# A change to a kernel

A Trainium2 kernel in Tile for eight cores. Each change is traced through the code before it is run; then its result is given, and at the end why.

## The inputs

From the reference program:

~~~python
kernel_name = 'mk_recurrent_d2_jaxref_r8_94a98e'
~~~

The reference program's inputs, by name, type and shape, before any split over the cores:

~~~text
L0_attn_x: bfloat16 [8, 512, 128]
L0_attn_Wq: bfloat16 [128, 128]
L0_attn_Wk: bfloat16 [128, 128]
L0_attn_Wv: bfloat16 [128, 128]
L0_attn_Wo: bfloat16 [128, 128]
L0_ffn_gate_w: bfloat16 [8, 128]
L0_ffn_expert_w: bfloat16 [8, 128, 128]
L1_attn_Wq: bfloat16 [128, 128]
L1_attn_bq: bfloat16 [128]
L1_attn_Wk: bfloat16 [128, 128]
L1_attn_bk: bfloat16 [128]
L1_attn_Wv: bfloat16 [128, 128]
L1_attn_bv: bfloat16 [128]
L1_attn_Wo: bfloat16 [128, 128]
L1_attn_bo: bfloat16 [128]
L1_attn_slopes: bfloat16 [16]
L1_ffn_Wg: bfloat16 [128, 8]
L1_ffn_W1: bfloat16 [8, 128, 256]
L1_ffn_W2: bfloat16 [8, 256, 128]
~~~

## The kernel

This version passes the check below. Lines that stand in the diff are not repeated here, as marked.

~~~python
import numpy as np
import concourse.bass as bass
from concourse import mybir
from concourse.kernels.custom_comms.mesh import tile_mesh_allgather_device
F = mybir.ActivationFunctionType
A = mybir.AluOpType
X = mybir.AxisListType.X
f32 = mybir.dt.float32
f16 = mybir.dt.float16
bf16 = mybir.dt.bfloat16
T = 4
SC = float(1.0 / np.sqrt(8.0))
NEG = -60000.0
def input_shard_spec():
    return {"L0_attn_x": (("core_a", "core_b", "hbm"), None, None)}
def _consts():
    QH = np.zeros((128, 4, 128), np.float32)
    QL, KH, KL = QH.copy(), QH.copy(), QH.copy()
    for g in range(4):
        for i in range(4):
            for r in range(8):
                s = 8 * (4 * g + i) + r
                QH[s, g, 32 * i + r] = 1
                QH[s, g, 32 * i + 8 + r] = 1
                QL[s, g, 32 * i + 16 + r] = 1
                KH[s, g, 32 * i + r] = 1
                KL[s, g, 32 * i + 8 + r] = 1
                KH[s, g, 32 * i + 16 + r] = 1
    ident = np.eye(128, dtype=np.float32)
    i32 = np.tile(np.eye(32, dtype=np.float32), (4, 1))
    MK = np.zeros((32, 4, 128), np.float32)
    MT = np.zeros((32, 4, 128), np.float32)
    n = np.arange(128)
    for c in range(4):
        for p in range(32):
            MT[p, c] = np.where(n > 32 * c + p, NEG, 0)
            MK[p, c] = np.where(32 * c + p > n, NEG, 0)
    perm = np.zeros((128, 128), np.float32)
    perm[n ^ 1, n] = 1
    a16 = np.concatenate([ident, perm], 1).astype(np.float16)
    b16 = np.concatenate([m.reshape(128, 512) for m in (KH, KL, QH, QL)], 1).astype(np.float16)
    c16 = np.concatenate([i32, np.tile(MK.reshape(32, 512), (4, 1)), np.tile(MT.reshape(32, 512), (4, 1))], 1).astype(np.float16)
    inv = 10000.0 ** (-np.arange(4) * 2.0 / 8)
    ang = np.arange(512)[None, :] * np.tile(np.repeat(inv, 2), 16)[:, None]
    sgn = np.tile(np.array([-1.0, 1.0]), 64)[:, None]
    sel2 = np.zeros((128, 36), np.float32)
    for i in range(4):
        for r in range(8):
            sel2[32 * i + r, 8 * i + r] = 1
            sel2[32 * i + 8 + r, 8 * i + r] = 1
        sel2[32 * i + 16, 32 + i] = 1
    pref = np.tile(np.arange(8, 0, -1, dtype=np.float32), (128, 4))
    p32 = np.arange(128) % 32
    onesc = np.stack([p32 == 26, p32 == 27, p32 == 24, p32 == 25], 1).astype(np.float32)
    pos = (((p32 == 24) | (p32 == 25))[:, None] * np.arange(512)[None, :]).astype(np.float32)
    a32 = np.concatenate([ident, onesc], 1).astype(np.float32)
    b32 = np.concatenate([np.cos(ang), sgn * np.sin(ang)], 1).astype(np.float32)
    c32 = np.concatenate([sel2, pref, pos], 1).astype(np.float32)
    return a16, b16, c16, a32, b32, c32
def kernel(tc, ins, outs):
    nc = tc.nc
    pe, dve, act, pool, sp = nc.tensor, nc.vector, nc.scalar, nc.gpsimd, nc.sync
    cs = _consts()
    dc = [nc.inline_tensor(m, name=f"own_const{k}") for k, m in enumerate(cs)]
    from collections import deque
    from contextlib import ExitStack
    with ExitStack() as es:
        cp = es.enter_context(tc.sbuf_pool(name="const", bufs=1))
        wk = es.enter_context(tc.sbuf_pool(name="work", bufs=3))
        pp = es.enter_context(tc.sbuf_pool(name="probs", bufs=12))
        psS = es.enter_context(tc.psum_pool(name="psS", bufs=3))
        psT = es.enter_context(tc.psum_pool(name="psT", bufs=3))
        psH = es.enter_context(tc.psum_pool(name="psH", bufs=1))
# ... lines 74 to 83 stand in the diff
                    sl = [(k, c + j) for j in range(n)]
                    if all(stamp[x] is not None for x in sl):
# ... lines 86 to 107 stand in the diff
        a16, b16, c16, a32, b32, c32 = ct
        wraw = [cp.tile([128, 4, 128], bf16, name=f"wraw{L}") for L in range(2)]
        sp.dma_start(out=x[:, 0, :], in_=xv[:, 0, :])
        act.dma_start(out=a16[:], in_=dc[0][:])
        sp.dma_start(out=wraw[0][:, 1, :], in_=ins["L0_attn_Wk"][:, :])
        act.dma_start(out=wraw[0][:, 0, :], in_=ins["L0_attn_Wq"][:, :])
        sp.dma_start(out=a32[:], in_=dc[3][:])
        act.dma_start(out=b32[:], in_=dc[4][:])
        sp.dma_start(out=wraw[0][:, 2, :], in_=ins["L0_attn_Wv"][:, :])
        sp.dma_start(out=b16[:], in_=dc[1][:])
        sp.dma_start(out=x[:, 1:4, :], in_=xv[:, 1:4, :])
        sp.dma_start(out=c16[:], in_=dc[2][:])
        sp.dma_start(out=wraw[0][:, 3, :], in_=ins["L0_attn_Wo"][:, :])
        ident32 = a32[:, 0:128]
        onesc = a32[:, 128:132]
        sel2 = c32[:, 0:36]
        sel2h = cp.tile([128, 36], f16, name="sel2h")
        pref = c32[:, 36:68].rearrange("p (t e) -> p t e", e=8)
        pos = c32[:, 68:580]
        cosT = b32[:, 0:512]
        sinT = b32[:, 512:1024]
        ident16 = a16[:, 0:128]
        perm16 = a16[:, 128:256]
        KH, KL, QH, QL = [b16[:, 512 * k:512 * k + 512].rearrange("p (g n) -> p g n", g=4) for k in range(4)]
        i32 = c16[:, 0:32]
        MT = c16[:, 544:1056].rearrange("p (c n) -> p c n", c=4)
        MK = c16[:, 32:544].rearrange("p (c n) -> p c n", c=4)
        sp.dma_start(out=c32[:], in_=dc[5][:])
        gw = cp.tile([8, 128], bf16, name="gw")
        sp.dma_start(out=gw[:], in_=ins["L0_ffn_gate_w"][:, :])
        ewraw = cp.tile([128, 8, 128], bf16, name="ewraw")
        sp.dma_start(out=ewraw[:], in_=ins["L0_ffn_expert_w"].rearrange("e f h -> f e h"))
        for k, n in enumerate(("Wq", "Wk", "Wv", "Wo")):
            sp.dma_start(out=wraw[1][:, k, :], in_=ins[f"L1_attn_{n}"][:, :])
        bx = cp.tile([128, 3, 4], bf16, name="bx")
        dve.memset(bx[:], 0.0)
        bor = cp.tile([128, 128], bf16, name="bor")
        dve.memset(bor[:], 0.0)
        sp.dma_start(out=bor[0:1, :], in_=ins["L1_attn_bo"][None, :])
        bvc = cp.tile([128, 1], bf16, name="bvc")
        sp.dma_start(out=bvc[:], in_=ins["L1_attn_bv"][:, None])
        for k, n in enumerate(("bq", "bk")):
            v = ins[f"L1_attn_{n}"].rearrange("(g b r) -> b r g", g=4, b=4)
            for b in range(4):
                sp.dma_start(out=bx[32 * b:32 * b + 8, k, :], in_=v[b])
        sv = ins["L1_attn_slopes"].rearrange("(g b) -> b g", g=4)
        for b in range(4):
            sp.dma_start(out=bx[32 * b + 24:32 * b + 26, 2, :], in_=sv[b].unsqueeze(0).to_broadcast([2, 4]))
        wg = cp.tile([128, 8], bf16, name="wg")
        sp.dma_start(out=wg[:], in_=ins["L1_ffn_Wg"][:, :])
        W1 = cp.tile([128, 8, 256], bf16, name="W1")
        sp.dma_start(out=W1[:], in_=ins["L1_ffn_W1"].rearrange("e d f -> d e f"))
        W2 = cp.tile([128, 8, 2, 128], bf16, name="W2")
        sp.dma_start(out=W2[:], in_=ins["L1_ffn_W2"].rearrange("e (c p) d -> p e c d", p=128))
        act.preload_act_table(F.Exp)
        mhalf = cp.tile([128, 1], f32, name="mhalf")
        dve.memset(mhalf[:], -0.5)
        st8 = {}
        for L in range(2):
            st8[L] = dict(
                hi=cp.tile([128, T, 128], f16, name=f"xnhi{L}"),
                lo=cp.tile([128, T, 128], f16, name=f"xnlo{L}"),
                Qa=cp.tile([128, 4, 512], f16, name=f"Qa{L}"),
                Ka=cp.tile([128, 4, 512], f16, name=f"Ka{L}"),
                VA=cp.tile([128, T, 16, 32], f16, name=f"VA{L}"),
                g2=cp.tile([128, T, 128], f32, name=f"g2{L}"),
                CB=cp.tile([128, 32, 128], f16, name=f"CB{L}"),
                XM=cp.tile([128, 8, T, 128], f16, name=f"XM{L}"),
                cd=dr.tile([32, 128], f16, name=f"cd{L}"),
            )
        s0, s1 = st8[0], st8[1]
        x1 = cp.tile([128, T, 128], f32, name="x1")
        x2 = cp.tile([128, T, 128], bf16, name="x2")
        HC = cp.tile([128, 16, 512], f16, name="HC")
        wT = [cp.tile([128, 5, 128], bf16, name=f"wT{L}") for L in range(2)]
# ... lines 183 to 215 stand in the diff
                slh = cp.tile([128, 4], f16, name="slh")
                pool.tensor_copy(slh[:], sl32[:])
                pool.tensor_tensor(out=sl32[:], in0=sl32[:], in1=slh[:], op=A.subtract)
                pool.tensor_scalar(out=sl32[:], in0=sl32[:], scalar1=onesc[:, 3:4], scalar2=None, op0=A.mult)
                sh = cp.tile([128, 4], f32, name="sh")
# ... lines 221 to 245 stand in the diff
            dve.bn_stats(out=st[:], in_=xin)
            mv = wk.tile([128, 2], f32, name="mv")
            dve.bn_aggr(out=mv[:], in_=st[:])
            ve = wk.tile([128, 1], f32, name="ve")
# ... lines 250 to 335 stand in the diff
        def st_ops(n):
            L, t, half = units[n // 8]
            gl, b = n % 8 // 4, n % 4
            Ka, Q2 = st8[L]["Ka"], Q2s[n // 8]
            g = half * 2 + gl
            nj = t + 1 if L == 0 else T
            rg = slice(32 * b, 32 * b + 32)
            ST = psT.tile([128, 512], f32, tag="T", name="ST")
            ops, masks = [], []
            for j in range(nj):
                ops.append((ST[:, j * 128:(j + 1) * 128], Ka[rg, g, j * 128:(j + 1) * 128], Q2[rg, gl, :], True, not (L == 0 and j == t), b))
            if L == 0:
                for c in range(4):
                    masks.append((ST[:, t * 128 + 32 * c:t * 128 + 32 * c + 32], MT[rg, c, :], i32[rg, :], False, c == 3, b))
            return ST, nj * 128, ops, masks
        def s_ops(i):
            L, t, half = units[i // 8]
            gl, b = i % 8 // 4, i % 4
            if i % 8 == 0:
                Ms[i // 8] = Mt[i // 8 % NM]
            W = (t + 1) * 128 if L == 0 else 512
            g = half * 2 + gl
            rg = slice(32 * b, 32 * b + 32)
            S = psS.tile([128, 512], f32, tag="S", name="S")
            ops = [(S[:, :W], st8[L]["Qa"][rg, g, t * 128:t * 128 + 128], st8[L]["Ka"][rg, g, 0:W], True, L == 1, b)]
            masks = []
            if L == 0:
# ... lines 363 to 368 stand in the diff
            for k in range(max(len(sts), len(ss))):
                a = sts[k] if k < len(sts) else (None, 0, [], [])
                b = ss[k] if k < len(ss) else (None, 0, [], [])
                seq = a[2][:1] + b[2] + a[2][1:]
                for c in range(4):
# ... lines 374 to 417 stand in the diff
            dve.tensor_tensor(
# ... lines 419 to 440 stand in the diff
                dve.tensor_tensor(out=s[:], in0=ps, in1=cbias[:], op=A.add)
                dve.tensor_tensor(out=s[:], in0=s[:], in1=g2, op=A.mult)
                dve.tensor_tensor(out=x2[:, t, :], in0=s[:], in1=x1[:, t, :], op=A.add)
# ... lines 444 to 451 stand in the diff
            dve.tensor_reduce(out=mx[:, :n], in_=gs, axis=X, op=A.max)
            eq = wk.tile([128, T, 8], f32, name="eq")
            dve.tensor_tensor(out=eq[:, :n], in0=gs, in1=bc(mx[:, :n]), op=A.is_equal)
            dve.tensor_tensor(out=eq[:, :n], in0=eq[:, :n], in1=pref[:, :n], op=A.mult)
            m2 = wk.tile([128, T], f32, name="m2")
            dve.tensor_reduce(out=m2[:, :n], in_=eq[:, :n], axis=X, op=A.max)
# ... lines 458 to 546 stand in the diff
            w2 = wk.tile([128, T], f32, name="w2")
            dve.tensor_tensor(out=w2[:, :n], in0=ee[:, :n], in1=w1[:, :n], op=A.mult)
            cc = wk.tile([128, T, 8], f32, name="cc")
# ... lines 550 to 710 stand in the diff
~~~

## The check

Each version is built for the chip and then run in the instruction-level simulator with its race detector on. The run must end, and the outputs must be finite and agree with the reference within bounds. A version can fail by a data race, a semaphore race, a deadlock, NaN or inf, wrong values, a read of memory that it has not written, or a refusal by the build. The simulator fills memory that was never written with NaN and refuses most reads of bytes that still belong to an earlier tile. Tile gives a tile its slot at its first write; tiles of one tag take their slots in the order in which the code first writes them, while other ready work may be reordered; a deadlock over slots is found when the kernel is built.

## Change 1, to the kernel above

~~~diff
--- before.py
+++ after.py
@@ -74,10 +74,20 @@
         dr = es.enter_context(tc.tile_pool(name="dr", bufs=1, space=bass.MemoryType.DRAM))
         def mm(out, lhsT, rhs, start, stop, **kw):
             return pe.matmul(out, lhsT, rhs, start=start, stop=stop, skip_group_check=True, **kw)
+        V = {"PE": 0.0, "ACT": 0.0, "DVE": 0.0, "Pool": 0.0}
+        HOP = 0.22
+        def use(e, cost, *deps):
+            V[e] = max([V[e]] + [d + HOP for d in deps]) + cost
+            return V[e]
+        def A_(n, *deps):
+            return use("ACT", 0.055 + 0.00083 * n, *deps)
+        def D_(n, *deps):
+            return use("DVE", 0.07 + 0.00104 * n, *deps)
+        def P_(k, *deps):
+            return use("PE", 0.107 * k, *deps)
         HB = [psH.tile([128, 4, 128], f32, name=f"HB{k}") for k in range(2)]
-        stamp = {(k, c): 8 * 0 + c for k in range(2) for c in range(4)}
-        clock = [100]
-        def grab(n=1):
+        stamp = {(k, c): 0.0 for k in range(2) for c in range(4)}
+        def peek(n):
             best = None
             for k in range(2):
                 for c in range(0, 4, n):
@@ -86,22 +96,17 @@
                         age = max(stamp[x] for x in sl)
                         if best is None or age < best[0]:
                             best = (age, sl)
-            if best is None:
-                return None
+            return best
+        def grab(n):
+            best = peek(n)
             for x in best[1]:
                 stamp[x] = None
             k, c = best[1][0]
+            V["PE"] = max(V["PE"], best[0] + HOP)
             return HB[k][:, c:c + n, :].rearrange("p c n -> p (c n)"), best[1]
-        def alloc(n=1):
-            while True:
-                r = grab(n)
-                if r is not None:
-                    return r
-                yield
-        def free(h):
-            clock[0] += 1
+        def free(h, t):
             for x in h:
-                stamp[x] = clock[0]
+                stamp[x] = t
         x = cp.tile([128, T, 128], bf16, name="x")
         xv = ins["L0_attn_x"][0].rearrange("(t p) d -> p t d", p=128)
         ct = [cp.tile(list(m.shape), f32 if k >= 3 else f16, name=f"cst{k}") for k, m in enumerate(cs)]
@@ -183,33 +188,35 @@
         woT = [cp.tile([128, 128], f32 if L == 0 else bf16, name=f"woT{L}") for L in range(2)]
         wx = cp.tile([128, 2, 16, 32], bf16, name="wx")
         QB = cp.tile([128, 4], f32, name="QB")
-        KC = cp.tile([128, 4, 512], f32, name="KC")
+        kb = cp.tile([128, 4], f32, name="kb")
         cbias = cp.tile([128, 128], f32, name="cbias")
         NM = 4
         Mt = [cp.tile([128, 4, 32], f16, name=f"Mt{k}") for k in range(NM)]
         for k in range(NM):
             dve.memset(Mt[k][:], 0.0)
         mi = [0]
-        def weights(L):
+        def weights(L, t0):
             for k, dst in ((1, 0), (0, 2)):
-                ps, h = yield from alloc(2)
+                ps, h = yield (2, t0)
                 mm(ps[:, 0:128], wraw[L][:, k, :], ident16, True, True)
                 if L == 0:
                     mm(ps[:, 128:256], wraw[L][:, k, :], perm16, True, True)
-                yield
+                p = P_(2 - L)
                 if L == 0:
                     act.copy(wT[0][:, dst:dst + 2, :], ps.rearrange("p (k n) -> p k n", k=2))
                 else:
                     act.copy(wx[:, dst // 2, :, 0:8], ps[:, 0:128].rearrange("p (h r) -> p h r", r=8))
-                free(h)
-            ps, h = yield from alloc(2)
+                r = A_(256 >> L, p)
+                free(h, r)
+            done[f"wqk{L}"] = r
+            ps, h = yield (2, t0)
             mm(ps[:, 0:128], wraw[L][:, 2, :], ident16, True, True)
             mm(ps[:, 128:256], wraw[L][:, 3, :], ident16, True, True)
-            yield
+            p = P_(2)
             act.copy(wT[L][:, 4, :], ps[:, 0:128])
             act.mul(woT[L][:], ps[:, 128:256], 0.5)
-            free(h)
-            yield
+            r = A_(300, p)
+            free(h, r)
             if L == 1:
                 sl32 = cp.tile([128, 4], f32, name="sl32")
                 pool.tensor_scalar(out=sl32[:], in0=bx[:, 2, :], scalar1=float(np.sqrt(8.0)), scalar2=None, op0=A.mult)
@@ -221,25 +228,20 @@
                 pool.tensor_scalar(out=sh[:], in0=slh[:], scalar1=onesc[:, 2:3], scalar2=None, op0=A.mult)
                 pool.tensor_tensor(out=QB[:], in0=sh[:], in1=sl32[:], op=A.add)
                 pool.tensor_tensor(out=QB[:], in0=QB[:], in1=bx[:, 0, :], op=A.add)
-                kb = cp.tile([128, 4], f32, name="kb")
                 pool.tensor_tensor(out=kb[:].rearrange("p (a c) -> p a c", c=2), in0=bx[:, 1, :].rearrange("p (a c) -> p a c", c=2), in1=onesc[:, 0:2].unsqueeze(1).to_broadcast([128, 2, 2]), op=A.add)
-                for g in range(4):
-                    for t in range(T):
-                        pool.tensor_scalar(out=KC[:, g, t * 128:(t + 1) * 128], in0=pos[:, t * 128:(t + 1) * 128], scalar1=kb[:, g:g + 1], scalar2=None, op0=A.add)
-                        if t % 2:
-                            yield
                 bvB = cp.tile([128, 128], bf16, name="bvB")
                 pool.tensor_copy(bvB[:], bvc[:].to_broadcast([128, 128]))
                 hal = cp.tile([128, 128], bf16, name="hal")
                 pool.memset(hal[:], 0.5)
-                yield
-                ps, h = yield from alloc()
+                q = use("Pool", 2.5)
+                ps, h = yield (1, max(q, r))
                 mm(ps, bvB[:], woT[1][:], True, False)
                 mm(ps, hal[:], bor[:], False, True)
-                yield
                 dve.tensor_copy(cbias[:], ps)
-                free(h)
-        def ln_T(L, t):
+                r = D_(128, P_(2))
+                free(h, r)
+            return r
+        def ln_T(L, t, t0):
             xin = (x if L == 0 else x1)[:, t, :]
             s = st8[L]
             st = wk.tile([128, 6], f32, name="st")
@@ -250,86 +252,100 @@
             dve.tensor_scalar(out=ve[:], in0=mv[:, 1:2], scalar1=1e-5, scalar2=None, op0=A.add)
             rs = wk.tile([128, 1], f32, name="rs")
             pool.tensor_tensor(out=rs[:], in0=ve[:], in1=mhalf[:], op=A.pow)
-            yield
+            r = use("DVE", 0.45, t0 - HOP)
+            r = use("Pool", 0.5, r)
             xn = wk.tile([128, 128], f32, name="xn")
             dve.tensor_scalar(out=xn[:], in0=xin, scalar1=mv[:, 0:1], scalar2=rs[:], op0=A.subtract, op1=A.mult)
-            yield
-            ps, h = yield from alloc()
+            r = max(V["DVE"], r + HOP) + 0.25
+            V["DVE"] += 0.25
+            ps, h = yield (1, r)
             pe.transpose(ps, xn[:], ident32)
-            yield
             act.copy(s["hi"][:, t, :], ps)
+            r = A_(128, P_(2))
+            done[f"hi{L}{t}"] = r
             dve.tensor_tensor(out=s["lo"][:, t, :], in0=ps, in1=s["hi"][:, t, :], op=A.subtract)
-            free(h)
-            yield
+            r = D_(128, r)
+            free(h, r)
+            return r
         def v_part(L, t):
             s = st8[L]
-            ps, h = yield from alloc()
+            ps, h = yield (1, done[f"n{L}{t}"])
             mm(ps, s["hi"][:, t, :], wT[L][:, 4, :], True, L == 1)
             if L == 0:
                 mm(ps, s["lo"][:, t, :], wT[L][:, 4, :], False, True)
-            yield
+            p = P_(2 - L)
             vp = ps.rearrange("p (h r) -> p h r", r=8)
             act.copy(s["VA"][:, t, :, 0:8], vp)
+            r = A_(128, p)
             if L == 0:
                 dve.tensor_tensor(out=s["VA"][:, t, :, 8:16], in0=vp, in1=s["VA"][:, t, :, 0:8], op=A.subtract)
-            free(h)
+                r = D_(128, r)
+            free(h, r)
+            return r
         def qk0(t, k, fast):
             s = s0
             sl = slice(t * 128, t * 128 + 128)
             w = 2 if k == 0 else 0
-            ps, h = yield from alloc(2)
+            ps, h = yield (2, max(done[f"n0{t}"], done["wqk0"]))
             for c in range(2):
                 o = ps[:, c * 128:(c + 1) * 128]
                 mm(o, wT[0][:, w + c, :], s["hi"][:, t, :], True, False)
                 mm(o, wT[0][:, w + c, :], s["lo"][:, t, :], False, True)
-            yield
-            eng = dve if fast else pool
+            p = P_(4)
+            eng, en, ec = (dve, "DVE", 0.2) if fast else (pool, "Pool", 0.4)
             hi = wk.tile([128, 128], f16, name="qkhi")
             lo = wk.tile([128, 128], f16, name="qklo")
             ta = wk.tile([128, 128], f32, name="ta")
             tb = wk.tile([128, 128], f32, name="tb")
             dve.tensor_tensor(out=ta[:], in0=ps[:, 0:128], in1=cosT[:, sl], op=A.mult)
             dve.tensor_tensor(out=tb[:], in0=ps[:, 128:256], in1=sinT[:, sl], op=A.mult)
-            free(h)
+            r = D_(260, p)
+            free(h, r)
             eng.tensor_tensor(out=ta[:], in0=ta[:], in1=tb[:], op=A.add)
-            yield
+            r = use(en, ec, r)
             act.copy(hi[:], ta[:])
+            r = A_(170, r)
             eng.tensor_tensor(out=lo[:], in0=ta[:], in1=hi[:], op=A.subtract)
-            yield
+            r = use(en, ec, r)
             H, Lo = (QH, QL) if k == 0 else (KH, KL)
             for half in range(2):
-                ps, h = yield from alloc(2)
+                ps, h = yield (2, r)
                 for i in range(2):
                     g = half * 2 + i
                     o = ps[:, i * 128:(i + 1) * 128]
                     mm(o, H[:, g, :], hi[:], True, False)
                     mm(o, Lo[:, g, :], lo[:], False, True)
-                yield
+                p = P_(4)
                 pv = ps.rearrange("p (g n) -> p g n", g=2)
                 if k == 0:
                     act.copy(s["Qa"][:, half * 2:half * 2 + 2, sl], pv)
+                    f = A_(256, p)
                 else:
                     for i in range(2):
                         act.activation(s["Ka"][:, half * 2 + i, sl], pv[:, i, :], F.Identity, bias=onesc[:, i:i + 1])
-                free(h)
+                    f = A_(540, p)
+                free(h, f)
+            return f
         def qk1(t, k):
             s = s1
             sl = slice(t * 128, t * 128 + 128)
             for half in range(2):
-                ps, h = yield from alloc(2)
+                ps, h = yield (2, done[f"hi1{t}"])
                 for i in range(2):
                     g = half * 2 + i
                     mm(ps[:, i * 128:(i + 1) * 128], wx[:, 1 - k, 4 * g:4 * g + 4, :].rearrange("p b r -> p (b r)"), s["hi"][:, t, :], True, True)
-                yield
-                gs = slice(half * 2, half * 2 + 2)
-                pv = ps.rearrange("p (g n) -> p g n", g=2)
-                if k == 1:
-                    dve.tensor_tensor(out=s["Ka"][:, gs, sl], in0=pv, in1=KC[:, gs, sl], op=A.add)
-                else:
-                    for i in range(2):
-                        g = half * 2 + i
-                        act.activation(s["Qa"][:, g, sl], pv[:, i, :], F.Identity, bias=QB[:, g:g + 1])
-                free(h)
+                p = P_(2)
+                for i in range(2):
+                    g = half * 2 + i
+                    o = ps[:, i * 128:(i + 1) * 128]
+                    if k == 1:
+                        dve.scalar_tensor_tensor(out=s["Ka"][:, g, sl], in0=o, scalar=kb[:, g:g + 1], in1=pos[:, sl], op0=A.add, op1=A.add)
+                        r = D_(128, p)
+                    else:
+                        act.activation(s["Qa"][:, g, sl], o, F.Identity, bias=QB[:, g:g + 1])
+                        r = A_(250, p)
+                free(h, r)
+            return r
         units = [(L, t, half) for L in range(2) for t in range(T) for half in range(2)]
         NH = 8 * len(units)
         Ms, Q2s, Osb, Ps, Ons = {}, {}, {}, {}, {}
@@ -363,6 +379,8 @@
                 for c in range(4):
                     masks.append((S[:, t * 128 + 32 * c:t * 128 + 32 * c + 32], MK[rg, c, :], i32[rg, :], False, c == 3, b))
             return S, W, ops, masks
+        exp_t, tbank, sbank = {}, [0.0] * 3, [0.0] * 3
+        red_t = {}
         def slot(ns, iz):
             sts = [st_ops(n) for n in ns]
             ss = [s_ops(i) for i in iz]
@@ -374,44 +392,57 @@
                     seq += a[3][c:c + 1] + b[3][c:c + 1]
                 for o, l, r, sta, sto, bb in seq:
                     mm(o, l, r, sta, sto, tile_position=(32 * bb, 0))
+                w = max(a[1], b[1]) * 0.00083 + (0.11 if a[3] or b[3] else 0) + (0.1 if k == 0 else -0.6 * min(512, max(a[1], b[1])) * 0.00083)
+                bk = ([tbank[0]] if a[1] else []) + ([sbank[0]] if b[1] else [])
+                p = use("PE", w, *bk)
                 if k < len(ss):
                     i = iz[k]
                     dve.tensor_reduce(out=Ms[i // 8][:, i % 4, 26 + i % 8 // 4:27 + i % 8 // 4], in_=b[0][:, :b[1]], axis=X, op=A.max, negate=True)
+                    sbank.pop(0)
+                    sbank.append(D_(b[1], p))
+                    red_t[i] = sbank[-1]
                 if k < len(sts):
                     P = pp.tile([128, 512], f16, name="P")
                     act.activation(P[:, :a[1]], a[0][:, :a[1]], F.Exp, scale=SC)
                     Ps[ns[k]] = P
+                    tbank.pop(0)
+                    tbank.append(A_(a[1], p))
+                    exp_t[ns[k]] = tbank[-1]
         def q2_gen(u):
             L, t, half = units[u]
-            ps, h = yield from alloc()
+            ps, h = yield (1, max(red_t[8 * u + k] for k in range(8)))
             mm(ps, Ms[u][:].rearrange("p a b -> p (a b)"), ident16, True, True)
-            yield
+            p = P_(1)
             Q2 = wk.tile([128, 2, 128], f16, name="Q2")
             dve.tensor_tensor(out=Q2[:], in0=ps.unsqueeze(1).to_broadcast([128, 2, 128]), in1=st8[L]["Qa"][:, half * 2:half * 2 + 2, t * 128:t * 128 + 128], op=A.add)
             Q2s[u] = Q2
-            free(h)
-        def pv_group(n, O):
+            r = D_(256, p)
+            free(h, r)
+            return r
+        def pv_gen(n):
             u = n // 8
             L, t, half = units[u]
-            g = half * 2 + n % 8 // 4
+            gl = n % 8 // 4
+            g = half * 2 + gl
             nj = t + 1 if L == 0 else T
             VA = st8[L]["VA"]
+            O, h = yield (1, max(exp_t[n - b] for b in range(4)))
             for j in range(nj):
                 for b in range(4):
                     mm(O[32 * b:32 * b + 32, :], VA[:, j, g * 4 + b, :], Ps[n - 3 + b][:, j * 128:(j + 1) * 128], j == 0, j == nj - 1, tile_position=(0, 32 * b))
-        def evac_o(u, gl, O, h):
-            L = units[u][0]
+            p = P_(nj + 1)
             if gl == 0:
                 Osb[u] = wk.tile([128, 2, 128], f32 if L == 0 else f16, name=f"Osb{L}")
             act.copy(Osb[u][:, gl, :], O)
-            free(h)
+            r = A_(128, p)
+            free(h, r)
+            return r
         def norm(u, On):
             L, t, half = units[u]
-            yield
-            ot, h = yield from alloc()
+            ot, h = yield (1, max(done[f"O{u}0"], done[f"O{u}1"]))
             for gl in range(2):
                 mm(ot[:, gl * 36:gl * 36 + 36], Osb[u][:, gl, :], sel2 if L == 0 else sel2h, True, True)
-            yield
+            p = P_(7 if L == 0 else 2)
             ov = ot[:, 0:72].rearrange("p (g c) -> p g c", c=36)
             rD = wk.tile([128, 2, 4], f32, name="rD")
             dve.reciprocal(rD[:], ov[:, :, 32:36])
@@ -419,22 +450,23 @@
                 out=On[:, half * 64:half * 64 + 64].rearrange("p (g i r) -> p g i r", g=2, r=8),
                 in0=ov[:, :, 0:32].rearrange("p g (i r) -> p g i r", r=8),
                 in1=rD[:].unsqueeze(3).to_broadcast([128, 2, 4, 8]), op=A.mult)
-            free(h)
-            yield
+            r = D_(220, p)
+            free(h, r)
+            return r
         def post(L, t, On):
-            ps, h = yield from alloc()
+            u = L * 8 + t * 2
+            ps, h = yield (1, max(done[f"o{u}"], done[f"o{u + 1}"]))
             if L == 0:
                 pe.transpose(ps, On[:], ident32)
             else:
                 mm(ps, On[:], ident16, True, True)
-            yield
             OT = wk.tile([128, 128], f32 if L == 0 else f16, name=f"OT{L}")
             act.copy(OT[:], ps)
-            free(h)
-            yield
-            ps, h = yield from alloc()
+            r = A_(128, P_(2))
+            free(h, r)
+            ps, h = yield (1, r)
             mm(ps, OT[:], woT[L][:], True, True)
-            yield
+            p = P_(4 if L == 0 else 1)
             s = wk.tile([128, 128], f32, name="s")
             g2 = st8[L]["g2"][:, t, :]
             if L == 1:
@@ -444,8 +476,9 @@
             else:
                 dve.tensor_tensor(out=s[:], in0=ps, in1=g2, op=A.mult)
                 dve.tensor_tensor(out=x1[:, t, :], in0=s[:], in1=x[:, t, :], op=A.add)
-            free(h)
-            yield
+            r = D_(128, p)
+            free(h, r)
+            return D_(128, r)
         def top1(gs, n):
             bc = lambda ap: ap.unsqueeze(2).to_broadcast([128, n, 8])
             mx = wk.tile([128, T], f32, name="mx")
@@ -458,89 +491,87 @@
             oh = wk.tile([128, T, 8], f32, name="oh")
             dve.tensor_tensor(out=oh[:, :n], in0=eq[:, :n], in1=bc(m2[:, :n]), op=A.is_equal)
             return mx, oh
-        def spread(L, oh, t0, n):
+        def spread(L, oh, t0, n, r):
             s = st8[L]
-            ps, h = yield from alloc()
+            ps, h = yield (1, r)
             pe.transpose(ps[:8 * n, :], oh[:, :n].rearrange("p t e -> p (t e)"), ident32)
-            yield
             cT = wk.tile([32, 128], f16, name="cT")
             dve.tensor_copy(cT[:8 * n, :], ps[:8 * n, :])
-            free(h)
-            r = slice(8 * t0, 8 * t0 + 8 * n)
-            sp.dma_start(out=s["cd"][r], in_=cT[:8 * n, :])
-            sp.dma_start(out=s["CB"][:, r], in_=s["cd"][r].unsqueeze(0).to_broadcast([128, 8 * n, 128]))
-            yield
+            r = D_(128, P_(2))
+            free(h, r)
+            rows = slice(8 * t0, 8 * t0 + 8 * n)
+            sp.dma_start(out=s["cd"][rows], in_=cT[:8 * n, :])
+            sp.dma_start(out=s["CB"][:, rows], in_=s["cd"][rows].unsqueeze(0).to_broadcast([128, 8 * n, 128]))
+            r += 8.0
             cbv = s["CB"][:].rearrange("p (t e) n -> p t e n", e=8)
+            xm = []
             for e in range(8):
                 pool.tensor_tensor(out=s["XM"][:, e, t0:t0 + n], in0=s["hi"][:, t0:t0 + n], in1=cbv[:, t0:t0 + n, e, :], op=A.mult)
-                yield
+                r += 0.1 + 0.26 * n
+                xm.append(r)
+            return xm
         def gate(L, w, t0, n):
             s = st8[L]
-            ps, h = yield from alloc()
+            ps, h = yield (1, max(done[f"n{L}{t}"] for t in range(t0, t0 + n)))
             for t in range(t0, t0 + n):
                 o = ps[:, (t - t0) * 8:(t - t0) * 8 + 8]
                 mm(o, s["hi"][:, t, :], w, True, False)
                 mm(o, s["lo"][:, t, :], w, False, True)
-            return ps[:, 0:8 * n].rearrange("p (t e) -> p t e", e=8), h
-        def silu2(L, t, y, h):
+            return ps[:, 0:8 * n].rearrange("p (t e) -> p t e", e=8), h, P_(n)
+        def silu2(L, t, y, h, p):
             s = st8[L]
             th = wk.tile([128, 128], f32, name="th")
             act.activation(th[:], y, F.Tanh, scale=0.5)
-            yield
             dve.scalar_tensor_tensor(out=s["g2"][:, t, :], in0=th[:], scalar=1.0, in1=y, op0=A.add, op1=A.mult)
-            free(h)
-            yield
+            r = D_(128, A_(128, p))
+            free(h, r)
+            return r
         ewT = cp.tile([128, 8, 128], bf16, name="ewT")
         gwT = cp.tile([128, 8], bf16, name="gwT")
+        xm_t = {}
         def ffn0():
-            ps, h = yield from alloc()
+            ps, h = yield (1, 12.0)
             mm(ps[:, 0:8], gw[:, :], ident16[0:8, 0:8], True, True)
-            yield
             dve.tensor_copy(gwT[:], ps[:, 0:8])
-            free(h)
-            yield
-            gs, h = yield from gate(0, gwT[:], 0, T)
-            yield
+            free(h, D_(8, P_(1)))
+            gs, h, p = yield from gate(0, gwT[:], 0, T)
             mx, oh = top1(gs, T)
-            free(h)
-            yield
-            yield from spread(0, oh, 0, T)
+            r = use("DVE", 0.6, p)
+            free(h, r)
+            xm_t[0] = yield from spread(0, oh, 0, T, r)
+            return r
         def ewt():
             for q in range(4):
-                ps, h = yield from alloc(2)
+                ps, h = yield (2, 14.0)
                 for e in range(2):
                     mm(ps[:, e * 128:(e + 1) * 128], ewraw[:, q * 2 + e, :], ident16, True, True)
-                yield
                 act.copy(ewT[:, q * 2:q * 2 + 2, :], ps.rearrange("p (e n) -> p e n", e=2))
-                free(h)
+                r = A_(256, P_(2))
+                free(h, r)
+            return r
         def ffn0_y(t):
-            y, h = yield from alloc()
+            y, h = yield (1, max(xm_t[0]))
             mm(y, s0["hi"][:, t, :], ident16, True, False)
             mm(y, s0["lo"][:, t, :], ident16, False, False)
             for e in range(8):
                 mm(y, s0["XM"][:, e, t, :], ewT[:, e, :], False, e == 7)
-            yield
-            yield from silu2(0, t, y, h)
+            return silu2(0, t, y, h, P_(10))
         def ffn1(t0, n):
-            gp, h = yield from gate(1, wg[:], t0, n)
-            yield
+            gp, h, p = yield from gate(1, wg[:], t0, n)
             bc = lambda ap: ap.unsqueeze(2).to_broadcast([128, n, 8])
             gs = wk.tile([128, T, 8], f32, name="gs")
             gs = gs[:, :n]
             dve.tensor_copy(gs, gp)
-            free(h)
+            free(h, D_(30, p))
             m1, oh1 = top1(gs, n)
-            yield
             gs2 = wk.tile([128, T, 8], f32, name="gs2")
             gs2 = gs2[:, :n]
             dve.scalar_tensor_tensor(out=gs2, in0=oh1[:, :n], scalar=-1e30, in1=gs, op0=A.mult, op1=A.add)
             m2, oh2 = top1(gs2, n)
             dd = wk.tile([128, T], f32, name="dd")
             dve.tensor_tensor(out=dd[:, :n], in0=m2[:, :n], in1=m1[:, :n], op=A.subtract)
-            yield
             ee = wk.tile([128, T], f32, name="ee")
             act.activation(ee[:, :n], dd[:, :n], F.Exp)
-            yield
             w1 = wk.tile([128, T], f32, name="w1")
             dve.tensor_scalar(out=w1[:, :n], in0=ee[:, :n], scalar1=1.0, scalar2=None, op0=A.add)
             dve.reciprocal(w1[:, :n], w1[:, :n])
@@ -550,161 +581,157 @@
             dve.tensor_tensor(out=oh1[:, :n], in0=oh1[:, :n], in1=bc(w1[:, :n]), op=A.mult)
             dve.tensor_tensor(out=oh2[:, :n], in0=oh2[:, :n], in1=bc(w2[:, :n]), op=A.mult)
             dve.tensor_tensor(out=cc[:, :n], in0=oh1[:, :n], in1=oh2[:, :n], op=A.add)
-            yield
-            yield from spread(1, cc, t0, n)
-        def ffn1_z(t0, n, ks):
-            for k in ks:
+            r = use("DVE", 2.0)
+            xm_t[1, t0] = yield from spread(1, cc, t0, n, r + 1.0)
+            return r
+        def ffn1_z(t0, n):
+            w = 2 if n == 2 else 1
+            for k in range(16):
                 e, c = k // 2, k % 2
-                ps, h = yield from alloc(2 if n == 2 else 1)
+                ps, h = yield (w, xm_t[1, 0 if t0 < 3 else 3][e])
                 mm(ps, W1[:, e, c * 128:(c + 1) * 128], s1["XM"][:, e, t0:t0 + n].rearrange("p t n -> p (t n)"), True, True)
-                yield
                 act.activation(HC[:, k, t0 * 128:(t0 + n) * 128], ps, F.Relu)
-                free(h)
+                r = A_(128 * n, P_(n))
+                free(h, r)
+            return r
         def ffn1_y(t):
-            y, h = yield from alloc()
+            y, h = yield (1, max(done[k] for k in (("zc",) if t == 3 else ("za", "zb"))))
             for k in range(16):
                 mm(y, HC[:, k, t * 128:(t + 1) * 128], W2[:, k // 2, k % 2, :], k == 0, k == 15)
-            yield
-            yield from silu2(1, t, y, h)
+            return silu2(1, t, y, h, P_(16))
         def send(t0, n):
             ev = cp.tile([128, 8, n * 128], bf16, name=f"every{t0}")
             tile_mesh_allgather_device(tc, ev[:], x2[:, t0:t0 + n, :].rearrange("p t d -> p (t d)"), "R p f -> S p R f", replica_groups=[list(range(8))])
             for t in range(n):
                 sp.dma_start(out=outs[0].rearrange("r (t p) d -> p t r d", p=128)[:, t0 + t], in_=ev[:, :, t * 128:(t + 1) * 128])
-            yield
-        NL = 8
-        lanes = [deque() for _ in range(NL)]
-        done = set()
-        def add(lane, key, gen, *waits):
-            def g():
-                for w in waits:
-                    while w not in done:
-                        yield
-                yield from gen
-                done.add(key)
-            lanes[lane].append(g())
-        def tick():
-            for lane in lanes:
-                while lane:
-                    try:
-                        next(lane[0])
-                        break
-                    except StopIteration:
-                        lane.popleft()
-        def need(*keys):
-            for _ in range(1000):
-                if all(k in done for k in keys):
-                    return
-                tick()
-            raise RuntimeError(keys)
-        def run(*gens):
-            for gen in gens:
-                for _ in gen:
-                    pass
+        done = {}
+        INF = 1e9
+        tasks = []
+        class Task:
+            def __init__(self, key, make, waits, bias):
+                self.key, self.make, self.waits, self.bias, self.gen, self.req = key, make, waits, bias, None, None
+            def advance(self, val=None):
+                try:
+                    if self.gen is None:
+                        self.gen = self.make()
+                        self.req = next(self.gen)
+                    else:
+                        self.req = self.gen.send(val)
+                except StopIteration as e:
+                    done[self.key] = e.value
+                    tasks.remove(self)
+                    finished(self.key)
+            def ready(self):
+                if self.gen is None:
+                    if not all(w in done for w in self.waits):
+                        return INF
+                    self.advance()
+                n, t = self.req
+                b = peek(n)
+                return INF if b is None else max(t, b[0]) + HOP
+            def go(self):
+                self.advance(grab(self.req[0]))
+        def add(key, make, *waits, bias=0.0):
+            tasks.append(Task(key, make, waits, bias))
+        def finished(key):
+            if key[0] == "O" and key[-1] == "1":
+                u = int(key[1:-1])
+                L, t, half = units[u]
+                if half == 0:
+                    Ons[L, t] = wk.tile([128, 128], f32 if L == 0 else f16, name=f"On{L}")
+                On = Ons[L, t]
+                add(f"o{u}", lambda: norm(u, On), f"O{u}0", bias=CH)
+                if half == 1:
+                    add(f"p{L}{t}", lambda: post(L, t, On), f"o{u - 1}", f"o{u}", f"y{L}{t}", bias=CH)
+                    if L == 0:
+                        add(f"n1{t}", lambda: ln_T(1, t, done[f"p0{t}"]), f"p0{t}", bias=CH)
+                        add(f"k1{t}", lambda: qk1(t, 1), f"hi1{t}", "w1", bias=CH)
+                        add(f"q1{t}", lambda: qk1(t, 0), f"hi1{t}", "w1", bias=CH)
+                        add(f"v1{t}", lambda: v_part(1, t), f"n1{t}", "w1", bias=CH)
+            if key == "p12":
+                send(0, 3)
+            if key == "p13":
+                send(3, 1)
+        CH, PVB, SLB, FIL = -3.0, -1.0, -1.0, 2.0
+        LEAD = 16
+        pos_ = {"n": 0, "s": 0, "q2": 0}
+        def s_ready():
+            i = pos_["s"]
+            if i >= NH or i >= pos_["n"] + LEAD:
+                return None
+            L, t, half = units[i // 8]
+            ks = [f"{k}0{t}" for k in "qk"] if L == 0 else [f"q1{t}"] + [f"k1{j}" for j in range(T)]
+            if not all(k in done for k in ks):
+                return None
+            return max([done[k] for k in ks] + [sbank[0]]) + HOP
+        def t_ready():
+            n = pos_["n"]
+            if n >= NH or f"Q{n // 8}" not in done:
+                return None
+            L, t, half = units[n // 8]
+            return max(done[f"Q{n // 8}"], tbank[0]) + HOP
+        def attn(now):
+            ts, ss = t_ready(), s_ready()
+            if ts is None and ss is None:
+                return None
+            both = [v for v in (ts, ss) if v is not None]
+            first = max(now, min(both))
+            useT = ts is not None and ts <= first + 0.25
+            useS = ss is not None and ss <= first + 0.25
+            return max(([ts] if useT else []) + ([ss] if useS else [])), useT, useS
+        def attn_go(useT, useS):
+            ns = [pos_["n"], pos_["n"] + 1] if useT else []
+            iz = [pos_["s"], pos_["s"] + 1] if useS else []
+            slot(ns, iz)
+            pos_["n"] += len(ns)
+            pos_["s"] += len(iz)
+            if iz and iz[-1] % 8 == 7:
+                u = iz[-1] // 8
+                add(f"Q{u}", lambda: q2_gen(u), bias=-5.0)
+            if ns and ns[-1] % 4 == 3:
+                m = ns[-1]
+                L, t, half = units[m // 8]
+                add(f"O{m // 8}{m % 8 // 4}", lambda: pv_gen(m), *[f"v{L}{j}" for j in range(t + 1 if L == 0 else T)], bias=PVB)
         E = mybir.EngineType
-        LEAD = 10
         for L in range(2):
             pool.memset(st8[L]["VA"][:].rearrange("p t h r -> p (t h r)").bitcast(f32), 0.0)
             pool.memset(st8[L]["VA"][:, :, :, 16:17], 1.0)
         pool.memset(wx[:].rearrange("p k h r -> p (k h r)").bitcast(f32), 0.0)
-        head = es.enter_context(ExitStack())
-        head.enter_context(tc.manual_schedule(engines={E.PE, E.DVE}))
-        add(0, "n00", ln_T(0, 0))
-        add(1, "w0", weights(0))
-        need("n00", "w0")
-        add(0, "k00", qk0(0, 1, True))
-        add(1, "q00", qk0(0, 0, True))
-        need("k00", "q00")
-        head.close()
+        dve.tensor_copy(sel2h[:], sel2)
         es.enter_context(tc.manual_schedule(engines={E.PE}))
-        add(2, "v00", v_part(0, 0))
-        for t in range(1, 4):
-            add(t, f"n0{t}", ln_T(0, t), *([f"q0{t - 1}"] if t > 1 else []))
-            add(t, f"k0{t}", qk0(t, 1, False))
-            add(t, f"q0{t}", qk0(t, 0, False))
-            add(t, f"v0{t}", v_part(0, t))
-        add(4, "e0", ewt(), "v01")
-        add(4, "w1", weights(1))
-        add(5, "f0", ffn0(), "n03")
-        for t in range(4):
-            add(5, f"y0{t}", ffn0_y(t), "e0")
-        dve.tensor_copy(sel2h[:], sel2)
-        add(5, "f1a", ffn1(0, 3), "n12")
-        add(4, "za", ffn1_z(0, 2, range(0, 16, 1)), "f1a")
-        add(5, "zb", ffn1_z(2, 1, range(0, 16, 1)), "f1a")
-        add(4, "y10", ffn1_y(0), "za", "zb")
-        add(4, "y11", ffn1_y(1))
-        add(5, "f1b", ffn1(3, 1), "n13")
-        add(5, "y12", ffn1_y(2), "za", "zb")
-        add(5, "zc", ffn1_z(3, 1, range(0, 16, 1)))
-        add(5, "y13", ffn1_y(3))
-        def finish_unit(u):
-            L, t, half = units[u]
-            if half == 0:
-                Ons[L, t] = wk.tile([128, 128], f32 if L == 0 else f16, name=f"On{L}")
-            add(0, f"o{u}", norm(u, Ons[L, t]))
-            if half == 1:
-                add(6, f"p{L}{t}", post(L, t, Ons[L, t]), f"o{u}", f"y{L}{t}")
-                if L == 0:
-                    add(6, f"n1{t}", ln_T(1, t))
-                    add(6, f"k1{t}", qk1(t, 1), "w1")
-                    add(7, f"q1{t}", qk1(t, 0), f"n1{t}", "w1")
-                    add(7, f"v1{t}", v_part(1, t))
-                elif t == 2:
-                    add(7, "send", send(0, 3), "p12")
-        si = [0]
-        def s_next(limit):
-            r = []
-            while len(r) < 2 and si[0] < min(limit, NH):
-                L, t, half = units[si[0] // 8]
-                if L == 0:
-                    need(f"q0{t}", f"k0{t}")
-                elif not all(f"{k}1{j}" in done for k in "qk" for j in range(T)):
-                    break
-                r.append(si[0])
-                si[0] += 1
-            return r
-        q2n = [0]
-        def q2_try():
-            while q2n[0] < len(units) and si[0] >= 8 * q2n[0] + 8:
-                add(0, f"Q{q2n[0]}", q2_gen(q2n[0]))
-                q2n[0] += 1
-        pend, evq = deque(), deque()
-        def flush(n):
-            while evq and evq[0][0] <= n - 2:
-                _, m, O, h = evq.popleft()
-                evac_o(m // 8, m % 8 // 4, O, h)
-                if m % 8 == 7:
-                    finish_unit(m // 8)
-            while pend and pend[0] <= n - 2:
-                r = grab()
-                if r is None:
-                    return
-                m = pend.popleft()
-                need(*[f"v{units[m // 8][0]}{j}" for j in range(units[m // 8][1] + 1 if units[m // 8][0] == 0 else T)])
-                pv_group(m, r[0])
-                evq.append((n, m, *r))
-        def drain(n):
-            k = 0
-            while pend or evq:
-                flush(n + 99 * k)
-                k += 1
-                tick()
-        for n in range(0, NH, 2):
-            if n == 64:
-                drain(n)
-                need(*[f"{k}13" for k in "qk"])
-            while si[0] < n + LEAD and n in (0, 64):
-                slot([], s_next(n + LEAD))
-                tick()
-                q2_try()
-            need(f"Q{n // 8}")
-            slot([n, n + 1], s_next(n + LEAD + 2))
-            flush(n)
-            if n % 4 == 2:
-                pend.append(n + 1)
-            tick()
-            q2_try()
-        drain(NH)
-        need("send", "p13")
-        run(send(3, 1))
+        add("w0", lambda: weights(0, 3.0), bias=-9.0)
+        for t in range(T):
+            add(f"n0{t}", lambda t=t: ln_T(0, t, 2.5 if t == 0 else 6.0), bias=-8.0)
+            add(f"k0{t}", lambda t=t: qk0(t, 1, t == 0), f"n0{t}", "wqk0", *([f"k0{t - 1}"] if t else []), bias=CH)
+            add(f"q0{t}", lambda t=t: qk0(t, 0, t == 0), f"n0{t}", "wqk0", *([f"k0{t - 1}"] if t else []), bias=CH)
+            add(f"v0{t}", lambda t=t: v_part(0, t), f"n0{t}", "w0", *([f"k0{t - 1}"] if t else []), bias=-1.0)
+            add(f"y0{t}", lambda t=t: ffn0_y(t), "f0", "e0", bias=0.0)
+            add(f"y1{t}", lambda t=t: ffn1_y(t), *(("zc",) if t == 3 else ("za", "zb")), bias=FIL)
+        add("f0", ffn0, *[f"n0{t}" for t in range(T)], "q01", bias=0.0)
+        add("e0", ewt, "q01", bias=FIL)
+        add("w1", lambda: weights(1, 16.0), "q02", bias=FIL)
+        add("f1a", lambda: ffn1(0, 3), "n10", "n11", "n12", bias=-1.0)
+        add("f1b", lambda: ffn1(3, 1), "n13", bias=-1.0)
+        add("za", lambda: ffn1_z(0, 2), "f1a", bias=FIL)
+        add("zb", lambda: ffn1_z(2, 1), "f1a", bias=FIL)
+        add("zc", lambda: ffn1_z(3, 1), "f1b", bias=FIL)
+        while tasks or pos_["n"] < NH:
+            now = V["PE"]
+            best = None
+            for tk in list(tasks):
+                r = tk.ready()
+                if r < INF:
+                    c = (0 if r <= now + 0.05 else 1, (r + tk.bias) if r <= now + 0.05 else r, tk)
+                    if best is None or c[:2] < best[:2]:
+                        best = c
+            a = attn(now)
+            if a is not None:
+                r = a[0]
+                c = (0 if r <= now + 0.05 else 1, (r + SLB) if r <= now + 0.05 else r, None)
+                if best is None or c[:2] < best[:2]:
+                    best = c
+            assert best is not None, [(k.key, k.waits) for k in tasks]
+            if best[2] is None:
+                attn_go(a[1], a[2])
+            else:
+                best[2].go()
~~~

### Trace

1. Hunks in order.
 - Lines 74–107: a host-side clock `V`, cost helpers, and `peek`/`grab`/`free` over `HB0`/`HB1` (eight 128-column pieces in two PSUM banks).
 - 183–247: `KC` is dropped, `kb` is hoisted, and `weights` yields requests `(width, time)`.
 - 250–349: `ln_T`, `v_part`, `qk0`, `qk1` in the same form; `qk1` uses one fused DVE op per g for K.
 - 379–480: `slot` records times; `q2_gen`, `pv_gen`, `norm`, `post` follow.
 - 491–606: gate, spread, FFN parts and `send`.
 - 607–end: lanes become a `Task` list scheduler. `LEAD` goes 10 to 16. The DVE manual section is gone and PE stays manual. `sel2h` is copied earlier.

2. Can `grab` meet `peek` returning None? Only a generator that yields while holding a piece could empty the bank. `weights`, `qk0`, `qk1`, `norm`, `post` and `ffn1_z` all call `free` before their next yield. `gate` returns its piece held, but `ffn0` frees it after `top1` and `ffn1` frees it after `dve.tensor_copy(gs, gp)`, both before `spread` yields. All eight pieces are therefore free at every decision.

3. Do two accumulation groups interleave in one HB bank? The Trainium skill's PSUM page says a start-flagged matmul clears the written bits of the whole bank in the quadrants it writes, so an open neighbour would lose its sum. No yield stands between the first and last matmul of any group: `ffn0_y` emits all ten, `ffn1_y` all sixteen, and `pv_gen` all `4*nj`. In `qk0` group c=0 closes with `False, True` before c=1 starts. PE keeps code order, so groups run one after another, except the four of `pv_gen`, which interleave but write four different quadrants, `O[32 * b:32 * b + 32, :]`. ACT and DVE reads of the same bank lie within one tile, whose accesses are tracked.

4. `qk1` for K: `scalar_tensor_tensor(out=Ka..., in0=o, scalar=kb[:, g:g + 1], in1=pos[:, sl], op0=A.add, op1=A.add)`. `o` is the only PSUM tensor input, `pos` is fp32 SBUF, `kb` is a [128,1] fp32 pointer, and the output is f16 in SBUF. The value is o+kb+pos, as with `KC`. `kb` is written in `weights(1)` before its last yield, and `k1{t}` waits on `"w1"`, which enters `done` only when that generator ends. `pos` comes from the `c32` load. The operand is legal and written.

5. Are all `done` values numbers where `max` reads them? `weights`, `ln_T`, `v_part`, `qk0`, `qk1`, `q2_gen`, `pv_gen`, `norm`, `post`, `ffn0`, `ewt`, `ffn1_z` and `silu2` return times. `silu2` holds no yield now, so `return silu2(...)` calls a plain function. `xm_t[1, 0 if t0 < 3 else 3]` matches the keys stored by `ffn1(0, 3)` and `ffn1(3, 1)`. Lambdas in `attn_go` and `finished` capture locals of that call; the setup loop binds `t=t`.

6. Keys: `"O110"` is u=11, gl=0 and `"O11"` is u=1, gl=1; `int(key[1:-1])` reads both rightly. Can `O{u}1` run before `O{u}0`, leaving `Osb[u]` missing? Both have bias `PVB` and the same v waits, and the gl=0 request has the earlier exp time. Ties go to the earlier list entry under `<`. gl=0 goes first.

7. Q2, three slots. S is bounded by `i >= pos_["n"] + LEAD`. The last pair of unit u starts at 8u+6, so it needs n > 8u-10, that is n ≥ 8u-8. Every ST of units up to u-2 has then been emitted, so u-3's slot can be released ahead of `q2_gen(u)`. `Mt` has four buffers: S of unit u+4 needs n ≥ 8u+18, beyond `q2_gen(u)`. Neither makes PE wait on a later PE instruction.

8. P, twelve slots. Could ST run so far ahead that an exp waits for a PV matmul later on PE? For group ending at m, `O` is ready at exp_t[m]+HOP. A slot starting at n has `tbank[0]` = exp of n-3, so only n=m+1 beats it at equal bias; n=m+3 ties, and tasks are compared before attention. Live P tiles stay near six to eight. The wait on `v` could stretch this: `v0{t}` carries a much older time at bias -1, and `v1{t}` has bias -3 with a time from n1t, before any layer-1 slot can open. The room holds.

9. `xn`, `qkhi` and `qklo`, three slots each. All four `n0` preambles are emitted on the first pass, so the fourth `xn` write waits for n00's transpose. Requests order as n00 (about 4.1), then n01, n02, n03 after 6.0, so that transpose is first on PE. `qk0` chains through `k0{t-1}`, and pending halves with equal bias go oldest first, so a fourth `hi` should not overtake the first.

10. `On0` and `On1`, three slots for four t each. The DVE write in `norm(6)` waits for `post(0,0)`, which waits for `y00`. If `norm(6)` preceded `post(0,0)` on PE, a later PE write into that HB bank could wait on that DVE op for ever. Times by hand: f0 starts near 12–13, spread adds 8, and the eight XM steps add 8×1.14=9.1, so `y00` comes near 32. Reduces cost 0.2, 0.34, 0.47 and 0.6 per head for t=0..3, so through unit 6 about 21 of reduces alone, from a start near 9, plus qk, Q2 and norm work on DVE of 7 or more, then ST and PV. That puts `norm(6)` near 38 or later. The order comes out right, by some microseconds and not by a wait.

11. Layer 1: f1a starts at n12, XM is complete some 19 later, and za/zb at bias 2 lag at most about 3 behind slots, so `post(1,0)` is near 30 after n12. Unit 14's norm comes after roughly seven eighths of 64×0.6 of reduces that begin only after n13, near 45. The margin is wider here.

12. `send(0, 3)` fires on `"p12"` alone; the old code emitted posts from one lane. Can p10 or p11 still be missing? y10, y11, y12 have equal readiness and list order 0,1,2. Posts share bias -3 with growing times, and their second requests carry growing ACT times. p12 ends last of the three, so `x2[:, 0:3]` is written before the gather is traced.

13. Stall of the host loop: after layer-0 S and ST run out, f0, e0, y0 and the posts remain runnable, so `assert best is not None` holds. In `attn`, `first >= min(both)` makes at least one flag true. `sel2h` reads `c32` after its load; DVE is no longer manual, so its early place does not pin the queue. The dropped DVE schedule removes an order, not a dependency. SBUF shrinks by `KC`.

14. Weighing: no certain fault was found. The riskiest access is the fourth `On0` tile's first write, closed only by the modelled times feeding `return INF if b is None else max(t, b[0]) + HOP`; if that order went wrong, the result would be a slot deadlock. The new operand in `qk1` is closed by the `"w1"` wait. The forecast is a pass.

Verdict before the run: it passes the check (chance of passing: 75 in 100).

### Result

The version deadlocked.

~~~text
concourse.bass_interp.DeadlockException: Deadlock detected!
Tile On1_3180 (needed by I-3213, InstTensorTensor from kernel.py::449) is waiting for a slot of tag 'On1' (without tag= or offset=, a tile's tag is its name) of pool 'work' (bufs=3); all of that tag's slots are held by On1_2376, On1_2651, On1_2902.
If the tiles on a line above must be live at the same time, raise bufs= for their tag or give some of them another tag.
Core 0, ins I-3216, InstMatmult from kernel.py::76 deadlocked waiting for instruction I-3213, InstTensorTensor from kernel.py::449 to complete in instruction I-3216
Core 0, ins I-3217, InstMatmult from kernel.py::76 deadlocked waiting for instruction I-3213, InstTensorTensor from kernel.py::449 to complete in instruction I-3217
Core 0, ins I-3217, InstMatmult from kernel.py::76 deadlocked waiting for instruction I-3216, InstMatmult from kernel.py::76 to start in instruction I-3217
Core 0, ins I-3218, InstMatmult from kernel.py::76 deadlocked waiting for instruction I-3216, InstMatmult from kernel.py::76 to start in instruction I-3218
Core 0, ins I-3219, InstMatmult from kernel.py::76 deadlocked waiting for instruction I-3218, InstMatmult from
~~~

## Trying a fix

The message, cut at its end, puts the `tensor_tensor` I-3213 of kernel.py line 449 in need of a fourth `On1` tile, On1_3180. Tiles 2376, 2651 and 2902 hold the three slots. These are layer 1's t=0..2, so this is `norm(14)`. Matmul I-3216 waits for I-3213, and PE keeps code order, so `post(1, 0)`, the last reader of the first tile, likely lies behind it. Steps 10 and 11 describe this cycle but trust modelled times. Step 11 misses that the key `max(t, b[0]) + HOP` follows recently freed HB pieces, so `za` and `zb`, at bias 2, can lose to attention at -1 repeatedly. The changed `finished` adds `norm` without waiting for old posts. Four live tiles per layer are needed. Separate `cp` tiles supply them without touching the scheduler, and cover `On0` too.

~~~diff
--- before.py
+++ after.py
@@ -639,5 +639,5 @@
                 L, t, half = units[u]
                 if half == 0:
-                    Ons[L, t] = wk.tile([128, 128], f32 if L == 0 else f16, name=f"On{L}")
+                    Ons[L, t] = cp.tile([128, 128], f32 if L == 0 else f16, name=f"On{L}{t}")
                 On = Ons[L, t]
                 add(f"o{u}", lambda: norm(u, On), f"O{u}0", bias=CH)
~~~

Each (L, t) now owns its tile, so no `norm` write waits for a `post`. The eight tiles take 3072 bytes per partition where the two old tags took 2304, and dropping `KC` freed 8192. The remaining risk is a second fault in the tail: `OT1` has three slots for four posts, and `send(0, 3)` relies on the posts ending in order. Bias -3 and list order should keep both right, so a pass is likely. Chance of passing: 82 in 100.

The patched version passed the check.

The run confirms that one tile per layer and t removes the deadlock; the patched version was not run on a chip. It cures the fault, adds no order and keeps the scheduler, for 768 bytes more per partition than the old tags. "Four live tiles per layer are needed" goes too far: three do where a post comes first. Nor does the key follow just any recently freed piece: `peek` takes the free piece, or pair, with the oldest release time. The message does not show how often `za` and `zb` lost to attention. `send(0, 3)` still waits on `"p12"` alone; adding `p10` and `p11` would make that order explicit.

## Why change 1 failed

The fourth `On1` tile, first written in `norm(14)`, needed a slot that only the PE read in an earlier layer-1 post could free, and a matmul on PE waited for that write. The message names the tile, its three holders and the waiting matmul. That the post stood behind that matmul follows from the code and from the patch's pass, since the message is cut before it could show a post.

Deciding rule: a tile of a full tag waits until a slot is released. With PE under `manual_schedule`, a release that needs a later PE instruction cannot come if an earlier one waits for it.

The kernel before the change also had three slots and no explicit wait. There the order in which its lanes were ticked happened to put a post ahead of the norm that needed its slot.

On a chip. The build stops while the instructions are being ordered, so no program exists and nothing reaches a chip.

The trace in hindsight. Step 11 went wrong, and with it the weighing in step 14, which named the fourth `On0` tile as the riskiest where the fourth `On1` tile deadlocked. Step 10 found the mechanism on `On0`; step 11 dismissed `On1` with "The margin is wider here", resting on a guessed post time and on a 45 of which only 7/8 × 64×0.6 = 33.6 was derived.

The other 11 or so were never derived. If they stand for the lead of n12 over n13, that lead is not assured: step 10 itself put `y00` near 32, and all four y0 tasks request the same `max(xm_t[0])`, though `p03` also waits for `o7`. Without those 11, 33.6 against 30 is a narrower margin than step 10's.

The 19 for XM recounts well enough (2.0 + 1.0 + 8.0 + 8×0.88 = 18.04, plus the transpose and copy). The further 16×0.2675 + 16×0.161 = 6.9 of ACT time for za and zb, against competing exps, was not summed. The lag of "at most about 3" is no bound either: the bias applies at each of the 32 requests, so the lag can be paid more than once.

Step 10 had already said "not by a wait", and `add(f"o{u}", lambda: norm(u, On), f"O{u}0", bias=CH)` shows no dependence on an earlier post. The patched version makes the estimate irrelevant, since no `On` tile has to take over another's slot.

To carry over. When a change replaces emission order with a cost-model scheduler on a manually ordered engine, count the tiles of each tag against `bufs`. Where there are more tiles than slots, look for something that always puts the releasing reader first: a wait in the host scheduler, or an emission order fixed by the code. An estimated time margin does neither; short of that, the order that the scheduler really emits has to be checked.
